# Vector-engine schedule of the attention score maxima around the per-block softmax division

A Trainium2 kernel in raw Bass, reviewed for correctness before it was run.

## The reference

~~~python
import numpy as np
import jax
import jax.numpy as jnp
def _softmax(x, axis=-1):
    return jax.nn.softmax(x, axis=axis)
def _gelu(x):
    return jax.nn.gelu(x, approximate=True)
def _silu(x):
    return jax.nn.silu(x)
def _sigmoid(x):
    return jax.nn.sigmoid(x)
def _layernorm(x, axis=-1, eps=1e-5):
    m = jnp.mean(x, axis=axis, keepdims=True)
    v = jnp.var(x, axis=axis, keepdims=True)
    return (x - m) / jnp.sqrt(v + eps)
def _scatter_add(tgt, idx, src, axis=0):
    return tgt.at[idx].add(src)
def _segment_sum(src, seg, n):
    return jax.ops.segment_sum(src, seg, n)
kernel_name = 'mk_conv_preact_d2_conv_nchw256_75f7cd'
def setup_inputs(seed: int = 0):
    np.random.seed(seed)
    _w = jnp.asarray
    def _rec_inputs():
        import jax
        import jax.numpy as jnp
        _gk = jax.random.key(seed)
        x = -0.0002928 + 1 * jax.random.normal(jax.random.fold_in(_gk, 1), (4, 256, 64, 64), jnp.float32)
        return x
    x = _rec_inputs()
    def _L0_conv_setup():
        import jax, jax.numpy as jnp
        import numpy as np
        C = 256
        CK = C // 8
        key = jax.random.key(seed)
        ks = jax.random.split(key, 7)
        sc = 0.05
        x = jax.random.normal(ks[0], (4, C, 64, 64), dtype=jnp.float32)
        Wq = jax.random.normal(ks[1], (CK, C), dtype=jnp.float32) * sc
        bq = jax.random.normal(ks[2], (CK,), dtype=jnp.float32) * sc
        Wk = jax.random.normal(ks[3], (CK, C), dtype=jnp.float32) * sc
        bk = jax.random.normal(ks[4], (CK,), dtype=jnp.float32) * sc
        Wv = jax.random.normal(ks[5], (C, C), dtype=jnp.float32) * sc
        bv = jax.random.normal(ks[6], (C,), dtype=jnp.float32) * sc
        gamma = jnp.array([0.5], dtype=jnp.float32)
        return {'x': x, 'Wq': Wq, 'bq': bq, 'Wk': Wk, 'bk': bk, 'Wv': Wv, 'bv': bv, 'gamma': gamma}
    _L0_conv_all = _L0_conv_setup()
    _L0_conv_in = {k: v for k, v in _L0_conv_all.items() if k in ('Wq', 'bq', 'Wk', 'bk', 'Wv', 'bv', 'gamma', )}
    del _L0_conv_all
    def _L1_conv_setup():
        import jax, jax.numpy as jnp
        import numpy as np
        C_MID = 32
        _ROWS = np.concatenate([np.arange(C_MID - i) + i for i in range(C_MID)])
        _COLS = np.concatenate([np.arange(C_MID - i) for i in range(C_MID)])
        def _bn_relu(y, g, b, m, v, eps=1e-05):
            inv = g / jnp.sqrt(v + eps)
            return jax.nn.relu(y * inv[:, None, None] + (b - m * inv)[:, None, None])
        key = jax.random.key(seed)
        ks = jax.random.split(key, 14)
        B, Cin, H, W = (16, 256, 64, 64)
        mid, T, Cout = (C_MID, C_MID * (C_MID + 1) // 2, 256)
        return {'x': jax.random.normal(ks[0], (B, Cin, H, W), jnp.float32), 'w1': jax.random.normal(ks[1], (mid, Cin), jnp.float32) * 0.05, 'b1': jax.random.normal(ks[2], (mid,), jnp.float32) * 0.05, 'g1': jax.random.uniform(ks[3], (mid,), jnp.float32, 0.5, 1.5), 'be1': jax.random.normal(ks[4], (mid,), jnp.float32) * 0.1, 'm1': jax.random.normal(ks[5], (mid,), jnp.float32) * 0.1, 'v1': jax.random.uniform(ks[6], (mid,), jnp.float32, 0.5, 1.5), 'w2': jax.random.normal(ks[7], (Cout, T), jnp.float32) * 0.05, 'b2': jax.random.normal(ks[8], (Cout,), jnp.float32) * 0.05, 'g2': jax.random.uniform(ks[9], (Cout,), jnp.float32, 0.5, 1.5), 'be2': jax.random.normal(ks[10], (Cout,), jnp.float32) * 0.1, 'm2': jax.random.normal(ks[11], (Cout,), jnp.float32) * 0.1, 'v2': jax.random.uniform(ks[12], (Cout,), jnp.float32, 0.5, 1.5)}
    _L1_conv_all = _L1_conv_setup()
    _L1_conv_in = {k: v for k, v in _L1_conv_all.items() if k in ('w1', 'b1', 'g1', 'be1', 'm1', 'v1', 'w2', 'b2', 'g2', 'be2', 'm2', 'v2', )}
    del _L1_conv_all
    return {
        "x": x,
        "L0_conv_Wq": _L0_conv_in["Wq"],
        "L0_conv_bq": _L0_conv_in["bq"],
        "L0_conv_Wk": _L0_conv_in["Wk"],
        "L0_conv_bk": _L0_conv_in["bk"],
        "L0_conv_Wv": _L0_conv_in["Wv"],
        "L0_conv_bv": _L0_conv_in["bv"],
        "L0_conv_gamma": _L0_conv_in["gamma"],
        "L1_conv_w1": _L1_conv_in["w1"],
        "L1_conv_b1": _L1_conv_in["b1"],
        "L1_conv_g1": _L1_conv_in["g1"],
        "L1_conv_be1": _L1_conv_in["be1"],
        "L1_conv_m1": _L1_conv_in["m1"],
        "L1_conv_v1": _L1_conv_in["v1"],
        "L1_conv_w2": _L1_conv_in["w2"],
        "L1_conv_b2": _L1_conv_in["b2"],
        "L1_conv_g2": _L1_conv_in["g2"],
        "L1_conv_be2": _L1_conv_in["be2"],
        "L1_conv_m2": _L1_conv_in["m2"],
        "L1_conv_v2": _L1_conv_in["v2"],
    }
def reference(x, L0_conv_Wq, L0_conv_bq, L0_conv_Wk, L0_conv_bk, L0_conv_Wv, L0_conv_bv, L0_conv_gamma, L1_conv_w1, L1_conv_b1, L1_conv_g1, L1_conv_be1, L1_conv_m1, L1_conv_v1, L1_conv_w2, L1_conv_b2, L1_conv_g2, L1_conv_be2, L1_conv_m2, L1_conv_v2):
    import jax
    import jax.numpy as jnp
    def _L0_conv_ref(x, Wq, bq, Wk, bk, Wv, bv, gamma):
        import jax, jax.numpy as jnp
        import numpy as np
        C = 256
        CK = C // 8
        B, Cc, H, W = x.shape
        xf = x.reshape(B, Cc, H * W)
        f = jnp.einsum('kc,bcn->bkn', Wq, xf) + bq[None, :, None]
        g = jnp.einsum('kc,bcn->bkn', Wk, xf) + bk[None, :, None]
        h = jnp.einsum('oc,bcn->bon', Wv, xf) + bv[None, :, None]
        s = jnp.einsum('bki,bkj->bij', f, g)
        beta = jax.nn.softmax(s, axis=1)
        o = jnp.einsum('bci,bij->bcj', h, beta)
        o = gamma[0] * o
        return o.reshape(B, Cc, H, W)
    def _L1_conv_ref(x, w1, b1, g1, be1, m1, v1, w2, b2, g2, be2, m2, v2):
        import jax, jax.numpy as jnp
        import numpy as np
        C_MID = 32
        _ROWS = np.concatenate([np.arange(C_MID - i) + i for i in range(C_MID)])
        _COLS = np.concatenate([np.arange(C_MID - i) for i in range(C_MID)])
        def _bn_relu(y, g, b, m, v, eps=1e-05):
            inv = g / jnp.sqrt(v + eps)
            return jax.nn.relu(y * inv[:, None, None] + (b - m * inv)[:, None, None])
        y = jnp.einsum('bchw,oc->bohw', x, w1) + b1[:, None, None]
        y = _bn_relu(y, g1, be1, m1, v1)
        yb = jnp.transpose(y, (0, 2, 3, 1))
        rows = jnp.asarray(_ROWS)
        cols = jnp.asarray(_COLS)
        packed = yb[..., rows] * yb[..., cols]
        z = jnp.einsum('bhwt,ot->bohw', packed, w2) + b2[:, None, None]
        return _bn_relu(z, g2, be2, m2, v2)
    def _gn(v, G=32, eps=1e-5):
        B_, C_, H_, W_ = v.shape
        g = v.reshape(B_, G, C_ // G, H_, W_)
        m = jnp.mean(g, axis=(2, 3, 4), keepdims=True)
        s = jnp.var(g, axis=(2, 3, 4), keepdims=True)
        return ((g - m) / jnp.sqrt(s + eps)).reshape(v.shape)
    def _ln_c(v, eps=1e-6):
        m = jnp.mean(v, axis=1, keepdims=True)
        s = jnp.var(v, axis=1, keepdims=True)
        return (v - m) / jnp.sqrt(s + eps)
    def _ln_t(v, eps=1e-5):
        m = jnp.mean(v, axis=-1, keepdims=True)
        s = jnp.var(v, axis=-1, keepdims=True)
        return (v - m) / jnp.sqrt(s + eps)
    def _to_tokens(v):
        B_, C_, H_, W_ = v.shape
        return v.reshape(B_, C_, H_ * W_).transpose(0, 2, 1)
    def _from_tokens(t, like):
        B_, C_, H_, W_ = like.shape
        return t.transpose(0, 2, 1).reshape(B_, C_, H_, W_)
    x = x + _L0_conv_ref(_gn(x), L0_conv_Wq, L0_conv_bq, L0_conv_Wk, L0_conv_bk, L0_conv_Wv, L0_conv_bv, L0_conv_gamma)
    x = x + _L1_conv_ref(_gn(x), L1_conv_w1, L1_conv_b1, L1_conv_g1, L1_conv_be1, L1_conv_m1, L1_conv_v1, L1_conv_w2, L1_conv_b2, L1_conv_g2, L1_conv_be2, L1_conv_m2, L1_conv_v2)
    return x
_drawn_inputs = setup_inputs
def setup_inputs(seed=0):
    import zlib
    import numpy as np
    out = dict(_drawn_inputs(seed))
    spreads = {}
    factors = {}
    for name, (base, spread) in spreads.items():
        noise = np.random.default_rng([zlib.crc32(name.encode()), seed]).standard_normal(out[name].shape)
        drawn = base * np.exp(spread * noise) if base else spread * noise
        out[name] = jnp.asarray(drawn.astype(out[name].dtype))
    for name, factor in factors.items():
        out[name] = (out[name] * factor).astype(out[name].dtype)
    return out
~~~

## The kernel before

This version passed the check below.

Parts that the change does not touch are left out, as marked.

~~~python
from contextlib import ExitStack
import concourse.bass as bass
from concourse import mybir
B, C, HW = 4, 256, 4096
CK = C // 8
MID = 32
PAIRS = MID * (MID + 1) // 2
P = 128
CH = 512
NCH = HW // CH
NT = HW // P
QT = CH // P
H2 = C // P
GROUP = 8
REM = PAIRS - 4 * P
W2C = 4 * P + 96
GN_EPS = 1e-5
BN_EPS = 1e-5
GN_MAX = 182.0
TINY = 1e-30
F16_TOP = 2.0 ** 15
QK_TOP = 2.0 ** 14
M_ROWS = (2.0 ** 14, 2.0 ** 3)
LO = 2.0 ** 11
EXP_SHIFT = 8.0
SLOTS = 4
LEAD = 5
V_BQ, V_BK, V_BV, V_GAMMA, V_B1, V_G1, V_BE1, V_M1, V_V1 = 0, 1, 2, 4, 5, 6, 7, 8, 9
V_B2, V_G2, V_BE2, V_M2, V_V2, V_FROW, V_N = 10, 12, 14, 16, 18, 20, 21
def build(nc, x, wq, wk, wv, w1, w2, vec, ident, gmean, sel, out):
    f32, f16 = mybir.dt.float32, mybir.dt.float16
    ACT = mybir.ActivationFunctionType
    ALU = mybir.AluOpType
    AX = mybir.AxisListType.X
    ds = bass.ds
    ctx = ExitStack()
    with ctx:
        def sb(name, shape, dt):
            return ctx.enter_context(nc.sbuf_tensor(name, shape, dt))
        def sem(name):
            return ctx.enter_context(nc.semaphore(name))
# ... lines 42 to 110 left out
        acc = [ctx.enter_context(nc.psum_tensor(f"acc{i}", [P, CH], f32)) for i in range(QT)]
        sps = [ctx.enter_context(nc.psum_tensor(f"sps{i}", [P, CH], f32)) for i in range(2)]
        tps = [ctx.enter_context(nc.psum_tensor(f"tps{i}", [P, CH], f32)) for i in range(2)]
# ... lines 114 to 166 left out
        AHEAD = 3
        LAST_PIECES = [(t, NCH - 1) for t in range(QT)] + [(QT, NCH - 2), (QT, NCH - 1)]
        FIRST_LAST = (NCH - 1) * LEAD - 1
        FIRST = 2
        NORM_AT = NCH - 4
        SPLITS = NT - QT + 1
        NLOADS = 9
        GN_STEPS = 6
        M_STEPS = 4
        xv = x.rearrange("b (h p) n -> b p h n", p=P)
        ov = out.rearrange("b (h p) n -> b p h n", p=P)
        R_BANK = [acc[1], acc[2], acc[3], tps[0], tps[1]]
        Y_BANK = acc[0]
        Z_BANK = sps
# ... lines 181 to 208 left out
            for par in range(2):
                sp.wait_ge(og_free[par], 16 * (B * NCH // 2 + 1))
        @block.vector
        def _(dve):
            V = nc.vector
            s = Steps(dve, set_dve)
            def col(k, n=1, p=P):
                return sc[0:p, k:k + n]
            def vc(k, n=1, p=P):
                return vs[0:p, k:k + n]
            carried = [0]
            def carry_wait():
                carried[0] = (carried[0] + 1) % 16
                V.memset(spare[:, carried[0]:carried[0] + 1], 0.0)
            counted = [0]
            def first_stats():
                c, h = divmod(counted[0], H2)
                counted[0] += 1
                if h == 0:
                    dve.wait_ge(x_in[c], 16)
                ins = V.bn_stats(bst[0][:, h, c], xa[:, h, c * CH:(c + 1) * CH])
                if counted[0] == H2 * NCH:
                    ins.then_inc(st_ok, 1)
            def s2(ins):
                ins.then_inc(set_dve, 1)
                s.n += 1
                if counted[0] < H2 * NCH:
                    first_stats()
                dve.wait_ge(set_dve, s.n)
            def magnitude(o, v, least, step=s):
                step(V.scalar_tensor_tensor(o, v, -1.0, v, ALU.mult, ALU.max))
                step(V.tensor_scalar(o, o, least, None, ALU.add))
            s(V.memset(gst[96:P, :], 0.0))
            mark["zeros"] = s.n
            dve.wait_ge(w_in, 16 * NLOADS)
            dve.wait_ge(set_pool, 1)
            s(V.tensor_scalar(col(K_W), vc(V_V1), BN_EPS, None, ALU.add))
            s(V.tensor_scalar(col(K_W + 1, 2), vc(V_V2, 2), BN_EPS, None, ALU.add))
            mark["variances"] = s.n
            s(V.tensor_copy(idh[:], idn[:]))
            s(V.tensor_reduce(col(K_NQ, 1, 96), wqn[:], AX, ALU.add, apply_absolute_value=True))
            s(V.tensor_reduce(col(K_NK, 1, 96), wkn[:], AX, ALU.add, apply_absolute_value=True))
            magnitude(col(K_U, 2, 96), vc(V_BQ, 2, 96), TINY)
            s(V.tensor_tensor(col(K_NQ, 2, 96), col(K_NQ, 2, 96), col(K_U, 2, 96), ALU.add))
            s(V.tensor_tensor(col(K_PR, 1, 96), col(K_NQ, 1, 96), col(K_NK, 1, 96), ALU.mult))
            mark["bounds"] = s.n
            dve.wait_ge(set_pe, 1)
            s(V.tensor_scalar(esc[:], tps[1][:, 0:1], GN_MAX ** 2 / QK_TOP ** 2, None, ALU.mult))
            s2(V.reciprocal(col(K_C2), esc[:]))
            s2(V.reciprocal(col(K_BB, 1, 96), col(K_NQ, 1, 96)))
            s2(V.scalar_tensor_tensor(col(K_T, 1, 96), col(K_NK, 1, 96), col(K_C2, 1, 96), col(K_BB, 1, 96),
                                     ALU.mult, ALU.mult))
            mark["ratio"] = s.n
            dve.wait_ge(set_pool, 3)
            s2(V.reciprocal(col(K_T, 1, 96), col(K_A, 1, 96)))
            s2(V.tensor_tensor(col(K_BB, 1, 96), col(K_T, 1, 96), col(K_C2, 1, 96), ALU.mult))
            s2(V.tensor_scalar(wqn[:], wqn[:], col(K_A, 1, 96), None, ALU.mult))
            s2(V.tensor_scalar(wkn[:], wkn[:], col(K_BB, 1, 96), None, ALU.mult))
            s2(V.tensor_tensor(bq[:], vc(V_BQ, 1, 96), col(K_A, 1, 96), ALU.mult))
            s2(V.tensor_tensor(bk[:], vc(V_BK, 1, 96), col(K_BB, 1, 96), ALU.mult))
            def moments(n, layer):
                g = Steps(dve, gn_dve, n * GN_STEPS)
                dve.wait_ge(st_ok, n + 1)
                carry_wait()
                for h in range(H2):
                    last = V.bn_aggr(bag[layer][:, h], bst[layer][:, h].rearrange("p c k -> p (c k)"))
                g(last)
                g(V.tensor_tensor(gmq[layer][:], bag[layer][:, :, 0], bag[layer][:, :, 0], ALU.mult))
                g(V.tensor_copy(gin[layer][:, :, 0], bag[layer][:, :, 0]))
                V.tensor_tensor(gin[layer][:, :, 1], bag[layer][:, :, 1], gmq[layer][:], ALU.add).then_inc(gn_in, 1)
            s2(V.tensor_reduce(col(K_RV, 2), wvn, AX, ALU.add, apply_absolute_value=True))
            s2(V.tensor_scalar(col(K_RV, 2), col(K_RV, 2), TINY, GN_MAX / F16_TOP, ALU.add, ALU.mult))
            s2(V.reciprocal(col(K_RW, 2), col(K_RV, 2)))
            for h in range(H2):
                s2(V.tensor_scalar(wvn[:, h], wvn[:, h], col(K_RW + h), None, ALU.mult))
            s2(V.tensor_scalar(vout[:], col(K_RV, 2), vc(V_GAMMA), None, ALU.mult))
            s2(V.tensor_scalar(gbv[:], vc(V_BV, 2), vc(V_GAMMA), None, ALU.mult))
            s2(V.tensor_scalar(mw[:, 4], mw[:, 0], 0.0, col(K_C2), ALU.mult, ALU.add))
            s2(V.tensor_scalar(mw[:, 4], mw[:, 4], EXP_SHIFT, None, ALU.mult))
            mark["scaled_qkv"] = s.n
            s2(V.tensor_reduce(col(K_MX, 2), w2n, AX, ALU.max, apply_absolute_value=True))
            s2(V.tensor_scalar(col(K_MX, 2), col(K_MX, 2), TINY, 2.0 ** -14, ALU.add, ALU.mult))
            s2(V.reciprocal(col(K_U, 2), col(K_MX, 2)))
            for h in range(H2):
                s2(V.tensor_scalar(w2n[:, h], w2n[:, h], col(K_U + h), None, ALU.mult))
            s2(V.tensor_reduce(col(K_RS1), w1n[:], AX, ALU.add, apply_absolute_value=True))
            s2(V.tensor_tensor(col(K_INV1), vc(V_G1), col(K_W), ALU.mult))
            s2(V.tensor_tensor(col(K_YB), col(K_RS1), col(K_INV1), ALU.mult))
            s2(V.tensor_scalar(col(K_RS1), col(K_RS1), TINY, 2.0 ** -7, ALU.add, ALU.mult))
            s2(V.reciprocal(col(K_U), col(K_RS1)))
            s2(V.tensor_scalar(w1n[:], w1n[:], col(K_U), None, ALU.mult))
            mark["scaled"] = s.n
            s2(V.tensor_tensor(col(K_T1), vc(V_B1), vc(V_M1), ALU.subtract))
            s2(V.scalar_tensor_tensor(col(K_T1), col(K_T1), col(K_INV1), vc(V_BE1), ALU.mult, ALU.add))
            magnitude(col(K_T), col(K_YB), 0.0, s2)
            s2(V.tensor_scalar(col(K_YB), col(K_T), GN_MAX, None, ALU.mult))
            magnitude(col(K_U), col(K_T1), 1e-15, s2)
            s2(V.tensor_tensor(col(K_YB), col(K_YB), col(K_U), ALU.add))
            s2(V.tensor_tensor(col(K_YB), col(K_YB), col(K_YB), ALU.mult))
            mark["squares"] = s.n
            dve.wait_ge(set_act, 1)
            V.tensor_tensor(wqT[:, 1], acc[0][:, 0:192].rearrange("p (h c) -> p h c", h=2), wqT[:, 0], ALU.subtract)
            V.tensor_tensor(wkT[:, 1], acc[1][:, 0:192].rearrange("p (h c) -> p h c", h=2), wkT[:, 0], ALU.subtract)
            s2(V.tensor_tensor(wvT[:, 1], acc[2][:].rearrange("p (h c) -> p h c", h=2), wvT[:, 0], ALU.subtract))
            mark["weights_qkv"] = s.n
            while counted[0] < H2 * NCH:
                first_stats()
            moments(0, 0)
            dve.wait_ge(set_pe, 4)
            s2(V.tensor_scalar(col(K_T), tps[1][:, 8:9], 1.0 / F16_TOP, None, ALU.mult))
            s2(V.reciprocal(col(K_A2), col(K_T)))
            mark["square"] = s.n
            s2(V.tensor_tensor(col(K_INV2, 2), vc(V_G2, 2), col(K_W + 1, 2), ALU.mult))
            s2(V.tensor_tensor(t2[:], vc(V_B2, 2), vc(V_M2, 2), ALU.subtract))
            s2(V.tensor_tensor(t2[:], t2[:], col(K_INV2, 2), ALU.mult))
            s2(V.tensor_tensor(t2[:], t2[:], vc(V_BE2, 2), ALU.add))
            s2(V.tensor_tensor(col(K_INV2, 2), col(K_INV2, 2), col(K_MX, 2), ALU.mult))
            def variance(n, layer):
                g = Steps(dve, gn_dve, n * GN_STEPS + 3)
                gs, gq, gv = gsb[layer], gmq[layer], gve[layer]
                dve.wait_ge(gn_pe, n + 1)
                g(V.tensor_copy(gs[:].rearrange("p h k -> p (h k)"), Y_BANK[:, 0:4]))
                g(V.tensor_tensor(gq[:], gs[:, :, 0], gs[:, :, 0], ALU.mult))
                g(V.tensor_tensor(gv[:], gs[:, :, 1], gq[:], ALU.subtract))
                V.tensor_scalar(gv[:], gv[:], 0.0, GN_EPS, ALU.max, ALU.add).then_inc(gn_var, 1)
            def bias(n, layer):
                dve.wait_ge(gn_pow, n + 1)
                V.scalar_tensor_tensor(nbias[layer][:], gsb[layer][:, :, 0], -1.0, rstd[layer][:], ALU.mult,
                                       ALU.mult).then_inc(gn_ok, 1)
            def normed(b, c):
                at = slice(c * CH, (c + 1) * CH)
                dve.wait_ge(xl_ok, (b * 2 + 1) * NCH + c + 1)
                for h in range(H2 if c < AHEAD else 1):
                    last = V.tensor_scalar(xn[:, c % 2, h], xs[:, h, at], rstd[1][:, h:h + 1], nbias[1][:, h:h + 1],
                                           ALU.mult, ALU.add)
                last.then_inc(xn_dve, 1)
            def first_normed(b, c):
                dve.wait_ge(xl_ok, b * (2 * NCH) + c + 1)
                for h in range(H2):
                    last = V.tensor_scalar(xn[:, c % 2, h], xa[:, h, c * CH:(c + 1) * CH], rstd[0][:, h:h + 1],
                                           nbias[0][:, h:h + 1], ALU.mult, ALU.add)
                last.then_inc(xn_first, 1)
            def first_low(b, layer):
                dve.wait_ge(xh_ok, b * (2 * NCH) + layer * NCH + 1)
                for h in range(H2):
                    last = V.tensor_tensor(xl[:, h, 0:CH], xn[:, 0, h], xh[:, h, 0:CH], ALU.subtract)
                last.then_inc(xl_ok, 1)
            def query_low(n, c):
                at = slice(c * CH, (c + 1) * CH)
                dve.wait_ge(f_hi, n + 1)
                V.scalar_tensor_tensor(fst[64:96, at], sps[0][64:96, :], bq[64:96], fst[64:96, at],
                                       ALU.add, ALU.subtract).then_inc(f_lo, 1)
            def key_low(n, c):
                at = slice(c * CH, (c + 1) * CH)
                dve.wait_ge(g_hi, n + 1)
                V.scalar_tensor_tensor(gst[32:64, at], sps[1][32:64, :], bk[32:64], gst[32:64, at],
                                       ALU.add, ALU.subtract).then_inc(g_lo, 1)
            def value_low(n, c, k):
                dve.wait_ge(h_hi, 2 * n + k + 1)
                t = c * QT + 2 * k
                V.tensor_tensor(htl[:, t:t + 2], h_bank(c, k)[:].rearrange("p (t c) -> p t c", t=2),
                                hth[:, t:t + 2, 0:C], ALU.subtract).then_inc(h_lo, 1)
            def piece_max(n, tile, c, par):
                dve.wait_ge(t_mm, n + 1)
                V.reduce_max(mx[:, ds(tile, 1), c], tps[par][:], AX).then_inc(t_free, 1)
            def tile_max(n, tile, k):
                dve.wait_ge(t_free, n + 2)
                carry_wait()
                V.tensor_reduce(nm[:, k:k + 1], mx[:, ds(tile, 1)], AX, ALU.max, negate=True).then_inc(nm_ok, 1)
            def finish_block(n, J, half_):
                dve.wait_ge(o_mm, 2 * n + half_ + 1)
                at = ds(J * CH, CH)
                V.scalar_tensor_tensor(xs[:, half_, at], tps[half_][:], vout[:, half_:half_ + 1],
                                       xa[:, half_, at], ALU.mult, ALU.add).then_inc(x1_ok, 1)
            def stats(n, J, half_):
                dve.wait_ge(x1_ok, 2 * n + half_ + 1)
                return V.bn_stats(bst[1][:, half_, ds(J, 1)].rearrange("p a k -> p (a k)"), xs[:, half_, ds(J * CH, CH)])
            def next_stats(b, c, h):
                dve.wait_ge(x_next, 16 * (b * NCH + c + 1))
                return V.bn_stats(bst[0][:, h, ds(c, 1)].rearrange("p a k -> p (a k)"), xa[:, h, ds(c * CH, CH)])
            def divide(b, J):
                n = b * NCH + J
                for j in range(QT):
                    if j + 1 < QT:
                        dve.wait_ge(acc_mm, n * (QT - 1) + j + 1)
                    else:
                        dve.wait_ge(p_free, SLOTS + (n + 1) * NT)
                    V.reciprocal(rinv[:, j:j + 1], acc[j][:, C:C + 1]).then_inc(rinv_ok, 1)
                for j in (2, 3):
                    dve.wait_ge(rinv_ok, n * QT + j + 1)
                    V.tensor_scalar(ot[:, j], acc[j][:, 0:C], rinv[:, j:j + 1], None, ALU.mult).then_inc(ot_dve, 1)
            def group(b, J, q, maxima=True, pending=True, finish=False, closing=False):
                k = J * QT + q
                T = b * (NT * NCH) + J * NT + q * 8
                N = b * (NT * NCH) + (k + LEAD) * 8
                for u in range(8):
                    dve.wait_ge(p32_ok, T + u + 1)
                    V.tensor_tensor(pl[:, u % SLOTS], p32[:, u % SLOTS], ph[:, u % SLOTS],
                                    ALU.subtract).then_inc(pl_ok, 1)
                    if closing and u == 7:
                        divide(b, J)
                    if u == 0 and pending:
                        piece_max(N - 1, k + LEAD - 1, 7, 1)
                        tile_max(N, k + LEAD - 1, (q + LEAD - 1) % QT)
                    if finish and u in (2, 3):
                        if u == 2:
                            dve.wait_ge(bv_ok, b + 1)
                        finish_block(b * NCH + J - 1, J - 1, u - 2)
                    if finish and u in (3, 4):
                        stats(b * NCH + J - 1, J - 1, u - 3)
                    if finish and u in (6, 7):
                        next_stats(b, J - 1, u - 6)
                    if maxima and u:
                        piece_max(N + u - 1, k + LEAD, u - 1, (u - 1) % 2)
            def products(n, g, par):
                rows = P if g < 4 else 96
                dve.wait_ge(sel_mm, 5 * n + g + 1)
                dve.wait_ge(y_ok, n + 1)
                V.tensor_tensor(pb[0:rows, g], ybig[0:rows, par], R_BANK[g][0:rows, :],
                                ALU.mult).then_inc(pb_ok, 1)
            def product_low(n, g):
                dve.wait_ge(qh_ok, 5 * n + g + 1)
                if g < 4:
                    V.scalar_tensor_tensor(ql[g], qh[g], -LO, pb[:, g], ALU.mult,
                                           ALU.add).then_inc(ql_ok, 1)
                else:
                    V.scalar_tensor_tensor(qh[g][64:96, :], qh[g][64:96, :], -LO, pb[64:96, g], ALU.mult,
                                           ALU.add).then_inc(ql_ok, 1)
            def y_low(n, par):
                dve.wait_ge(yh_ok, n + 1)
                V.scalar_tensor_tensor(yst[32:64, par], yst[32:64, par], -LO, ybig[32:64, par], ALU.mult,
                                       ALU.add).then_inc(yl_ok, 1)
            variance(0, 0)
            dve.wait_ge(set_act, 2)
            V.tensor_tensor(w1T[:, 1], acc[3][:, 0:256].rearrange("p (h c) -> p h c", h=2), w1T[:, 0], ALU.subtract)
            V.tensor_tensor(w2T[:, 1, 0:2], sps[0][:].rearrange("p (g c) -> p g c", g=2), w2T[:, 0, 0:2], ALU.subtract)
            V.tensor_tensor(w2T[:, 1, 2:4], sps[1][:].rearrange("p (g c) -> p g c", g=2), w2T[:, 0, 2:4], ALU.subtract)
            s(V.tensor_tensor(w2r[32:64, :], tps[0][32:64, 0:C], w2r[32:64, :], ALU.subtract))
            mark["weights"] = s.n
            bias(0, 0)
            dve.wait_ge(gn_ok, 1)
            first_normed(0, 0)
            dve.wait_ge(xn_first, 1)
            first_low(0, 0)
            first_normed(0, 1)
            dve.wait_ge(set_pool, 4)
            s(V.tensor_tensor(col(K_T), col(K_AA), col(K_AA), ALU.mult))
            s(V.reciprocal(col(K_IA), col(K_T)))
            s(V.tensor_scalar(sc2[:], col(K_INV2, 2), col(K_IA), None, ALU.mult))
            s(V.tensor_scalar(col(K_AA), col(K_AA), LO, None, ALU.mult))
            s(V.tensor_tensor(col(K_T), col(K_INV1), col(K_RS1), ALU.mult))
            s(V.tensor_tensor(s1a[:], col(K_T), col(K_AA), ALU.mult))
            s(V.tensor_tensor(t1a[:], col(K_T1), col(K_AA), ALU.mult))
            with dve.Fori(0, B) as b:
                for c in range(NCH):
                    n = b * NCH + c
                    def early(t, c=c):
                        if c and t < LEAD:
                            i = (c - 1) * LEAD + t
                            piece_max(b * (NT * NCH) + i, t, c - 1, i % 2)
                    early(0)
                    query_low(n, c)
                    early(1)
                    key_low(n, c)
                    if c < NCH - 1:
                        value_low(n, c, 0)
                    early(2)
                    if c < NCH - 1:
                        value_low(n, c, 1)
                    early(3)
                    if c < NCH - 1:
                        early(4)
                for i, (t, c) in enumerate(LAST_PIECES):
                    i += FIRST_LAST
                    piece_max(b * (NT * NCH) + i, t, c, i % 2)
                    if (t, c) == (QT - 1, NCH - 1):
                        dve.wait_ge(t_free, b * (NT * NCH) + i + 1 + 2)
                        carry_wait()
                        V.tensor_reduce(nm[:, 0:QT], mx[:, 0:QT], AX, ALU.max, negate=True).then_inc(nm_ok, QT)
                        value_low(b * NCH + NCH - 1, NCH - 1, 0)
                        value_low(b * NCH + NCH - 1, NCH - 1, 1)
                for t in range(QT, LEAD):
                    dve.wait_ge(m_rows, b * NT + t - QT + 1)
                    tile_max(b * (NT * NCH) + NCH * LEAD, t, t % QT)
                group(b, 0, 0, pending=False)
                with dve.Fori(0, NCH - 2) as J:
                    for q in (1, 2, 3):
                        group(b, J, q, closing=(q == 3))
                    group(b, J + 1, 0, finish=True)
                for q in (1, 2, 3):
                    group(b, NCH - 2, q, maxima=(q < 3), closing=(q == 3))
                group(b, NCH - 1, 0, maxima=False, pending=False, finish=True)
                for q in (1, 2, 3):
                    group(b, NCH - 1, q, maxima=False, pending=False, closing=(q == 3))
                for h in range(H2):
                    finish_block(b * NCH + NCH - 1, NCH - 1, h)
                for h in range(H2):
                    last = stats(b * NCH + NCH - 1, NCH - 1, h)
                last.then_inc(st_ok, 1)
                moments(b * 2 + 1, 1)
                variance(b * 2 + 1, 1)
                bias(b * 2 + 1, 1)
                dve.wait_ge(gn_ok, b * 2 + 2)
                normed(b, 0)
                dve.wait_ge(xn_dve, b * NCH + 1)
                first_low(b, 1)
                for c in range(1, AHEAD):
                    normed(b, c)
                y_low(b * NCH, 0)
                products(b * NCH, 0, 0)
                products(b * NCH, 1, 0)
                for c in range(NCH):
                    n = b * NCH + c
                    more = c + 1 < NCH
                    product_low(n, 0)
                    products(n, 2, c % 2)
                    product_low(n, 1)
                    products(n, 3, c % 2)
                    if more:
                        y_low(n + 1, (c + 1) % 2)
                    product_low(n, 2)
                    products(n, 4, c % 2)
                    if c == NORM_AT + 1:
                        bias(b * 2 + 2, 0)
                        dve.wait_ge(gn_ok, b * 2 + 3)
                    product_low(n, 3)
                    if more:
                        products(n + 1, 0, (c + 1) % 2)
                    product_low(n, 4)
                    if more:
                        products(n + 1, 1, (c + 1) % 2)
                    if c + AHEAD < NCH:
                        normed(b, c + AHEAD)
                    if c in (NORM_AT + 1, NORM_AT + 2):
                        first_normed(b + 1, c - NORM_AT - 1)
                    if c == 0:
                        for h in range(H2):
                            last = next_stats(b, NCH - 1, h)
                        last.then_inc(st_ok, 1)
                    if c == 1:
                        moments(b * 2 + 2, 0)
                    if c == NORM_AT:
                        variance(b * 2 + 2, 0)
        @block.gpsimd
        def _(pool):
            nc.gpsimd.memset(exps[:, 0:3], -0.5).then_inc(xl_ok, 2)
            nc.gpsimd.memset(exps[:, 3:4], 0.5).then_inc(t_free, 2)
            nc.gpsimd.memset(carrier[:], 0.0).then_inc(z_ok, 2)
            nc.gpsimd.memset(mrow[:, 0:1], 0.0).then_inc(p_free, SLOTS)
            nc.gpsimd.memset(mrow[:, 1:2], 0.0).then_inc(ot_act, 2)
            nc.gpsimd.memset(ones[:, 0:P // 4], 1.0).then_inc(ot_dve, 2)
            nc.gpsimd.memset(mrow[:, 2:QT], 0.0).then_inc(m_ok, QT)
            nc.gpsimd.memset(hth[:, :, C:C + 1], 1.0).then_inc(og_free[0], 16)
            nc.gpsimd.memset(ones[:, P // 4:P // 2], 1.0).then_inc(og_free[1], 16)
            for i in range(2):
                nc.gpsimd.memset(mw[:, i], M_ROWS[i])
                nc.gpsimd.memset(mw[:, 2 + i], 1 / M_ROWS[i])
            nc.gpsimd.memset(ones[:, P // 2:], 1.0).then_inc(set_pool, 1)
            pool.wait_ge(set_pool, 1)
            pool.wait_ge(set_dve, mark["variances"])
            nc.gpsimd.tensor_tensor(sc[:, K_W:K_W + 3], sc[:, K_W:K_W + 3], exps[:, 0:3],
                                    ALU.pow).then_inc(set_pool, 1)
            pool.wait_ge(set_dve, mark["ratio"])
            nc.gpsimd.tensor_tensor(sc[0:96, K_A:K_A + 1], sc[0:96, K_T:K_T + 1], exps[0:96, 3:4],
                                    ALU.pow).then_inc(set_pool, 1)
            pool.wait_ge(set_dve, mark["square"])
            nc.gpsimd.tensor_tensor(sc[:, K_AA:K_AA + 1], sc[:, K_A2:K_A2 + 1], exps[:, 3:4],
                                    ALU.pow).then_inc(set_pool, 1)
            def power(n, layer):
                pool.wait_ge(gn_var, n)
                nc.gpsimd.tensor_tensor(rstd[layer][:], gve[layer][:], exps[:, 0:2], ALU.pow).then_inc(gn_pow, 1)
            def low(b, layer, c):
                at = slice(c * CH, (c + 1) * CH)
                pool.wait_ge(xh_ok, (b * 2 + layer) * NCH + c + 1)
                if layer:
                    pool.wait_ge(xn_dve, b * NCH + c + 1)
                elif c < FIRST:
                    pool.wait_ge(xn_first, b * FIRST + c + 1)
                else:
                    pool.wait_ge(xn_act, b * (NCH - FIRST) + c + 1 - FIRST)
                for h in range(H2):
                    last = nc.gpsimd.tensor_tensor(xl[:, h, at], xn[:, c % 2, h], xh[:, h, at], ALU.subtract)
                last.then_inc(xl_ok, 1)
            def split_max(n, k, splits):
                pool.wait_ge(nm_ok, n + 1)
                pool.wait_ge(m_ok, n + 1)
                wide = k.stop - k.start
                step = Steps(pool, m_pool, splits * M_STEPS)
                tt = nc.gpsimd.tensor_tensor
                def wt(i):
                    return mw[:, i, 0:wide]
                step(tt(r3[:, k], nm[:, k], wt(4), ALU.add))
                step(tt(mrow[:, k, 96], r3[:, k], wt(2), ALU.mult))
                step(tt(r2[:, k], mrow[:, k, 96], wt(0), ALU.mult))
                step(tt(r1[:, k], r3[:, k], r2[:, k], ALU.subtract))
                tt(mrow[:, k, 97], r1[:, k], wt(3), ALU.mult).then_inc(m_rows, wide)
            def residual(b, c):
                pool.wait_ge(z_ok, 2 * (b * NCH + c + 2))
                pool.wait_ge(og_free[c % 2], 16 * (b * (NCH // 2) + c // 2 + 1))
                for h in range(H2):
                    last = nc.gpsimd.tensor_tensor(og[:, c % 2, h], xs[:, h, c * CH:(c + 1) * CH],
                                                   zt[:, c % 2, h], ALU.add)
                last.then_inc(res_ok, 1)
# ... lines 612 to 645 left out
        def _(act):
            A = nc.scalar.activation
# ... lines 648 to 706 left out
            def group(b, J, q, rows=True, finish=False):
                k = J * QT + q
                T = b * (NT * NCH) + J * NT + q * 8
                for u in range(8):
# ... lines 711 to 716 left out
                    if rows and u == 5:
                        act.wait_ge(m_mm, b * NT + k + LEAD)
                        A(gst[96:98, ds((k + LEAD - 1) * P, P)], tps[0][96:98, 0:P], ACT.Copy).then_inc(m_ok, 1)
            def y_out(n, par):
                act.wait_ge(y_mm, n + 1)
# ... lines 722 to 798 left out
        def _(pe):
# ... lines 800 to 871 left out
            def group(b, J, q, maxima=True, rows=True, finish=False, end=False):
                k = J * QT + q
                T = b * (NT * NCH) + J * NT + q * 8
                N = b * (NT * NCH) + (k + LEAD) * 8
                for u in range(8):
# ... lines 877 to 883 left out
                    if rows and u == 4:
                        tile = k + LEAD - 1
                        if maxima:
                            pe.wait_ge(t_free, N + u + 1)
                        pe.wait_ge(m_rows, b * NT + tile + 1)
                        mm(tps[0][:, 0:P], mrow[:, (q + LEAD - 1) % QT], idh[:], start=True,
                           stop=True).then_inc(m_mm, 1)
                    if finish and u in (2, 3):
                        n = b * NCH + J - 1
                        if maxima:
                            pe.wait_ge(t_free, N + u + 1)
                        transposed(n, u - 2)
# ... lines 896 to 905 left out
                    if finish and u in (2, 3):
                        pe.wait_ge(x1_ok, 2 * n + u - 1)
                    if maxima:
                        piece(N + u, k + LEAD, u, u % 2)
                    pe.wait_ge(pl_ok, T + u + 1)
                    for j in range(QT):
# ... lines 912 to 936 left out
            with pe.Fori(0, B) as b:
                for c in range(NCH):
                    def early(t, c=c):
                        if c and t < LEAD:
                            if t == 0:
                                pe.wait_ge(f_lo, b * NCH + c)
                                pe.wait_ge(g_lo, b * NCH + c)
                            if t == QT and c == 1:
                                pe.wait_ge(g_lo, b * NCH + 2)
                            i = (c - 1) * LEAD + t
                            piece(b * (NT * NCH) + i, t, c - 1, i % 2)
                    pe.wait_ge(xl_ok, b * (2 * NCH) + c + 3)
# ... lines 949 to 962 left out
                for i, (t, c) in enumerate(LAST_PIECES):
# ... lines 964 to 966 left out
                    piece(b * (NT * NCH) + i, t, c, i % 2)
                pe.wait_ge(t_free, b * (NT * NCH) + NCH * LEAD + 2)
                for t in range(QT):
                    pe.wait_ge(m_rows, b * NT + t + 1)
# ... lines 971 to 981 left out
                for q in (1, 2):
                    group(b, NCH - 2, q)
                group(b, NCH - 2, 3, maxima=False)
                group(b, NCH - 1, 0, maxima=False, rows=False, finish=True)
                for q in (1, 2):
                    group(b, NCH - 1, q, maxima=False, rows=False)
                group(b, NCH - 1, 3, maxima=False, rows=False, end=True)
                for h in range(H2):
                    transposed(b * NCH + NCH - 1, h)
# ... lines 991 to 1037 left out
def kernel(x, L0_conv_Wq, L0_conv_bq, L0_conv_Wk, L0_conv_bk, L0_conv_Wv, L0_conv_bv, L0_conv_gamma,
# ... lines 1039 to 1064 left out
    for k, v in ((V_BQ, L0_conv_bq), (V_BK, L0_conv_bk)):
        vec[:96, k] = np.tile(np.asarray(v), 3)
    vec[:, V_GAMMA] = np.asarray(L0_conv_gamma)[0]
    for k, v in ((V_B1, L1_conv_b1), (V_G1, L1_conv_g1), (V_BE1, L1_conv_be1), (V_M1, L1_conv_m1),
                 (V_V1, L1_conv_v1)):
        vec[:, k] = np.tile(np.asarray(v), 4)
# ... lines 1071 to 1074 left out
    arrays = {
        "x": np.ascontiguousarray(np.asarray(x).reshape(B, C, HW)),
        "wq": np.tile(np.asarray(L0_conv_Wq), (3, 1)),
        "wk": np.tile(np.asarray(L0_conv_Wk), (3, 1)),
        "wv": np.ascontiguousarray(np.asarray(L0_conv_Wv).reshape(H2, P, C).transpose(1, 0, 2)),
        "w1": np.tile(np.asarray(L1_conv_w1), (4, 1)),
# ... lines 1081 to 1087 left out
    args = [nc.dram_tensor(k, a.shape, mybir.dt.from_np(a.dtype), kind="ExternalInput").ap()
            for k, a in arrays.items()]
    args.append(nc.dram_tensor("out", (B, C, HW), mybir.dt.float32, kind="ExternalOutput").ap())
# ... lines 1091 to 1094 left out
~~~

## The change

At the end of each block `J` the vector engine runs `divide`, which waits for the last accumulating matmuls of that block. Until now the last score piece of the tile being prepared was reduced only after that, in the first step of the next group. The change reduces that piece in the closing group, ahead of `divide`, so its PSUM bank is released sooner and the tensor engine can go on with the next tile's scores. The next group, with `q == 0`, then skips that reduction and does only `tile_max`.

~~~diff
--- before.py
+++ after.py
@@ -405,11 +405,14 @@
                     dve.wait_ge(p32_ok, T + u + 1)
                     V.tensor_tensor(pl[:, u % SLOTS], p32[:, u % SLOTS], ph[:, u % SLOTS],
                                     ALU.subtract).then_inc(pl_ok, 1)
                     if closing and u == 7:
+                        if maxima:
+                            piece_max(N + 7, k + LEAD, 7, 1)
                         divide(b, J)
                     if u == 0 and pending:
-                        piece_max(N - 1, k + LEAD - 1, 7, 1)
+                        if q:
+                            piece_max(N - 1, k + LEAD - 1, 7, 1)
                         tile_max(N, k + LEAD - 1, (q + LEAD - 1) % QT)
                     if finish and u in (2, 3):
                         if u == 2:
                             dve.wait_ge(bv_ok, b + 1)
~~~

## The check

The check is the build for the chip, then a run in the instruction-level simulator with its race detector on. The run must end, and the outputs must be finite and agree with the reference within bounds. The ways it can end:

A. it passes
B. a data race: two accesses to the same memory (SBUF, PSUM or DRAM) that nothing orders, a PSUM bank conflict among them
C. a semaphore race: a wait that different increments can meet, or an increment or clear that is not ordered with a wait and can change what the wait sees
D. deadlock or hang: instructions wait on each other for ever, whether the build finds the cycle, the simulator stops, or the run times out
E. NaN or inf turns up in an output or on the way
F. wrong values: finite, but they differ from the reference by more than the check allows
G. a read of memory that was never written or still holds another tile's data, or an access out of bounds
H. the build refuses the kernel: no space, an operand or instruction that the hardware rules do not allow, or a check of the builder such as low-precision accumulation
I. the chip stops the program with an error

## The review, before the run

**Riskiest: `tps[0]`/`tps[1]`, guarded by the counter `t_free`.** PE writes score pieces alternately into the two banks. DVE reads each in `piece_max` and adds one to `t_free`.

The body of `piece` is hidden, but its guard can be read from neighbouring lines. `pe.wait_ge(t_free, N + u + 1)` precedes other uses of these banks, and `t_free` starts at 2. So piece n may be written once `t_free` is at least n+1, meaning n-1 reductions are finished. That stands for "piece n-2 has been read" only if DVE reduces pieces in ascending order.

The new call stands at `if closing and u == 7`. The reduction of piece 6 is still the last statement of the same trip: `if maxima and u: piece_max(N + u - 1, k + LEAD, u - 1, (u - 1) % 2)`. At u = 7 the DVE order is therefore `pl`, piece N+7, `divide`, piece N+6. The order is inverted.

With b=0, J=0, q=3: k=3, T=24, N=64.
- After u=6, pieces 0..69 are reduced and `t_free` = 72.
- `piece_max(71, 8, 7, 1)` needs `t_mm` >= 72. PE issues piece 71 at its u=7 once `t_free` >= 72, which holds.
- Its increment makes `t_free` = 73, while piece 70 in `tps[0]` is still unread.
- PE's next group has k=4, N=72. Its u=0 piece is number 72, into `tps[0]`, and it waits for `t_free` >= 73. That is already met.
- DVE is then in `divide`: four reciprocals and two scalings, with waits on `acc_mm`, `p_free` and `rinv_ok`. Only afterwards does it read `tps[0]` for piece 70.

Nothing orders PE's write of piece 72 after DVE's read of piece 70. PE's `pl_ok` wait for the new group comes after `piece` in PE's stream. A hidden wait on `ot_dve` or `rinv_ok` would not help, since `divide` also precedes the late read. The read's own wait, `t_mm` >= 71, is long satisfied. A PE write and a DVE read of one PSUM bank are unordered, and the Trainium skill's PSUM page makes that a collision between engines. If PE wins, `mx[:, 8, 6]` takes the maximum of tile 9, piece 0. This recurs at every closing group that has `maxima`.

**Deadlock.** PE issues piece N+7 before its `pl_ok` wait and the u=7 accumulations from `pl` that follow it. `divide` already waits for those accumulations, so the new wait needs nothing that `divide` did not need. No cycle.

**Counts.** Each piece is still reduced once. The q=3 groups in the J loop do piece 7 early, and the following `group(b, J + 1, 0, finish=True)` skips it through `if q:`. `group(b, NCH - 2, 3)` has `maxima=False`, and the next group has `pending=False`. The pending piece at q=1, 2, 3 still comes from the group before. Totals of `t_free` are unchanged.

**`tile_max`.** It waits for `t_free` >= N+2, so all eight reductions are complete before `mx` is read, in either order.

**`tps[1]`.** Piece N+9 needs `t_free` >= N+10, which comes after both reductions. Safe. The `transposed` and row-transpose uses at u=2, 3, 4 of the next group come later still.

**Semaphore identity.** After set-up every `t_free` increment comes from DVE in program order, so each wait is met by one definite increment. The increment simply certifies the wrong bank.

**Build, shapes, initialisation.** The call has the same operands and symbolic index as before. `q` is a Python integer. Nothing unwritten is read.

**Numerics.** A maximum from another tile is a softmax shift, so it may partly cancel or may push the exponent out of range. The unordered access is reported before any comparison.

Least trust: `piece_max(N + 7, k + LEAD, 7, 1)` placed ahead of the same trip's `piece_max(N + 6, ...)`.

A 3%, B 91%, C 2%, D 2%, E 0.5%, F 1%, G 0.2%, H 0.2%, I 0.1%.

Forecast: B.

## The result

The version failed with a data race.

~~~text
PsumBankConflict: PSUM bank conflict (core 0): PE WRITE(tps0) and the earlier DVE READ(tps0) both use PSUM bank 6, partitions 0-31, and nothing orders them: the earlier instruction is DVE instruction #255 and engine PE is only synchronized with DVE instructions through #254. Two engines may not access one 2048-byte PSUM bank within the same 32-partition quadrant at the same time, reads included and whether or not their bytes overlap (here partitions 0-127 on DVE and 0-127 on PE): the bank is one single-ported RAM per partition and the hardware does not arbitrate. On trn2 the NEFF runs to completion and NRT reports TRAINIUM_NC_ERROR_TYPE_PSUM_COLLISION (NRT_EXEC_COMPLETED_WITH_ERR, code 1004), a colliding read can return corrupted data and a colliding Activation or DVE write is mostly dropped; measured for every pairing of a PE write, an Activation read or write and a DVE read or write in one block, clean across quadrants and across banks. Order the two with a semaphore wait, or put them on different banks. (neuron-cc's scheduler fences such pairs, in a pass concourse does not run; Tile serializes the accesses to each PSUM bank.)
Prior Instruction I-1210 : DVE TensorReduce out=[dt.float32@mx_set:R[DVE_tmp_1215][[256, 128], [8, 1]]] in=[dt.float32@tps0_set:[[512, 128], [1, 512]]] op=AluOpType.max axis=AxisListType.X  update:S[t_free]++1
Current Instruction I-5353 :  PE Matmult out=[dt.float32@tps0_set:[[512, 128], [1, 512]]] in=[dt.float16@fst_set:[[4096, 96], [1, 512]], dt.float16@gst_set:R[PE_tmp_5351][[4096, 96], [1, 128]]] start_tensor_calc=True stop_tensor_calc=True tile_size=(128, 128) tile_position=(0, 0)  update:S[t_mm]++1
~~~

## The repair

A later version passed the same check. Against the failing version:

~~~diff
--- before.py
+++ after.py
@@ -401,33 +401,34 @@
                 k = J * QT + q
                 T = b * (NT * NCH) + J * NT + q * 8
                 N = b * (NT * NCH) + (k + LEAD) * 8
                 for u in range(8):
                     dve.wait_ge(p32_ok, T + u + 1)
                     V.tensor_tensor(pl[:, u % SLOTS], p32[:, u % SLOTS], ph[:, u % SLOTS],
                                     ALU.subtract).then_inc(pl_ok, 1)
                     if closing and u == 7:
                         if maxima:
-                            piece_max(N + 7, k + LEAD, 7, 1)
+                            for v in (6, 7):
+                                piece_max(N + v, k + LEAD, v, v % 2)
                         divide(b, J)
                     if u == 0 and pending:
                         if q:
                             piece_max(N - 1, k + LEAD - 1, 7, 1)
                         tile_max(N, k + LEAD - 1, (q + LEAD - 1) % QT)
                     if finish and u in (2, 3):
                         if u == 2:
                             dve.wait_ge(bv_ok, b + 1)
                         finish_block(b * NCH + J - 1, J - 1, u - 2)
                     if finish and u in (3, 4):
                         stats(b * NCH + J - 1, J - 1, u - 3)
                     if finish and u in (6, 7):
                         next_stats(b, J - 1, u - 6)
-                    if maxima and u:
+                    if maxima and u and not (closing and u == 7):
                         piece_max(N + u - 1, k + LEAD, u - 1, (u - 1) % 2)
             def products(n, g, par):
                 rows = P if g < 4 else 96
                 dve.wait_ge(sel_mm, 5 * n + g + 1)
                 dve.wait_ge(y_ok, n + 1)
                 V.tensor_tensor(pb[0:rows, g], ybig[0:rows, par], R_BANK[g][0:rows, :],
                                 ALU.mult).then_inc(pb_ok, 1)
             def product_low(n, g):
                 dve.wait_ge(qh_ok, 5 * n + g + 1)
~~~

## Which parts matter

Each of these was run through the same check:

- only the part of the repair at lines 410 to 410 (from `piece_max(N + 7, k + LEAD, 7, 1)`) of the failing version: failed with a data race ("RaceCondition: Single-core race (core 0) / READ(mx) without proper synchronization with prior op WRITE(mx) which is DVE instruction #256, but this READ is only synchronized with DVE instructions through #253. / Prior Instruction I-1218 : DVE TensorReduce wait:S[t_mm]>=R[DVE_tmp_1163] out=[dt.float32@mx_set:R[DVE_tmp_1171][[256, 128], [8, 1]]] in=[dt.float32@tps0_set:[[512, 128], [1, 512]]] op=AluOpType.max axis=AxisListType.X  update:S[t_free]++1")
- only the part of the repair at lines 424 to 424 (from `if maxima and u:`) of the failing version: deadlocked ("DeadlockException: Deadlock detected! / simulate(): machine quiescent with 16 timeline(s) still parked — deadlock: /   core 0 I-1228: parked on SemWait { wait: SyncWait { sync_type: semaphore, id: 136, ant_name: Some("t_free"), wait_mode: sem_ge_reg, wait_value: None, wait_reg: Some("DVE_tmp_1225") }, receive_overhead_ns: 7 }")

## Why

**The fault.** The new call under `if closing and u == 7:` runs `piece_max(N + 7, k + LEAD, 7, 1)`, then `divide`. The reduction of the piece before it is still at the bottom of the same trip: `if maxima and u: piece_max(N + u - 1, ...)`. DVE therefore reduces piece N+7 before piece N+6.

`t_free` is a bare count. PE uses it as proof that a particular bank has been read, which holds only while pieces are reduced in ascending order. The guard inside `piece` is not printed. The neighbouring `pe.wait_ge(t_free, N + u + 1)` implies that piece n waits for n+1.

**The numbers, at b=0, J=0, q=3, where N=64.**
- `t_free` starts at 2. After u=6, pieces 0 to 69 are reduced and it is 72.
- Piece 71, in `tps[1]`, raises it to 73.
- Piece 72 goes to `tps[0]` and needs 73, so the count admits it. Piece 70, also in `tps[0]`, has not been read.

**The instruction count agrees.** Counting DVE instructions from the start gives:

| Stretch | Last number |
|---|---|
| set-up, up to `Fori` over b | 103 |
| chunk loop | 167 |
| `LAST_PIECES` | 177 |
| `tile_max` of tile 4 | 179 |
| group q=0 | 194 |
| q=1 | 212 |
| q=2 | 230 |
| q=3, through u=6 | 246 |

In u=7, `pl` is #247 and piece 71 is #248. The reciprocals are #249 to #252 and the scalings #253 and #254. The late read of piece 70 is #255.

The tool names #255 as the unordered read of `tps0`, with PE synchronised through #254. Instruction #254 is the last scaling of `divide`, which increments `ot_dve`. PE was thus already ordered after `divide`, by a route that is not printed, but not after the read that follows it. The PE instruction reads `fst` and `gst` and updates `t_mm`, so it is a score piece. By the implied guard it is piece 72, because piece 74 would need `t_free` at 75, a value reached only after #255.

**The repair.** It needs both of its parts.

The loop `for v in (6, 7)` puts piece 70 before piece 71, ahead of `divide`. The value 73 then again means that `tps[0]` has been read.

The condition `not (closing and u == 7)` removes the old reduction of piece N+6. In the closing groups with `maxima=False`, that statement was already skipped.

- **First part alone.** Piece 70 is reduced twice, as #248 and again as #256, after piece 71 (#249), the reciprocals (#250 to #253) and the scalings (#254, #255). `tile_max` waits for 74, which #249 already reaches. DVE's wait on `rinv_ok` covers only up to #253, so the write of `mx` by #256 is unordered with the read. These are the numbers in that run's message.
- **Second part alone.** Piece 70 is never reduced, and `t_free` stops at 73. In DVE's stream, `tile_max` at u=0 of the next group waits for 74. The next increment, from piece 72's `piece_max` at u=1, lies later in the same stream. DVE waits for itself. The parked wait is on `t_free` through a DVE register, which fits.

Together the two parts restore the order that the count stands for, so they cure the fault rather than silence the check. The `if q:` line is unchanged. It only keeps piece 7 from being reduced again in the q=0 group.

**Not settled.** The text of the guard in `piece`, and the path by which PE learnt of #254, are in lines left out.

## On a chip

Yes, it could do harm. The Trainium skill's PSUM page says that a TensorE write and a VectorE read on one bank and quadrant at the same time are not arbitrated: the run ends with status 1004 and the read can return wrong data. If PE's write came wholly first, `mx` would hold the maximum of another tile's piece; whether the two accesses would overlap on a given run is not shown, since PE was already held back until `divide` had finished.

## The review in hindsight

The review was right in cause, place and letter. The deciding step was to treat `t_free` as a count and ask which read each value certifies: "So piece n may be written once `t_free` is at least n+1 … That stands for 'piece n-2 has been read' only if DVE reduces pieces in ascending order." It then listed the statements of the u=7 trip in order, found piece N+7 ahead of piece N+6, and put numbers to it (72, 73, piece 72 admitted while piece 70 is unread).

It also closed the escape that the run proved relevant: "A hidden wait on `ot_dve` or `rinv_ok` would not help, since `divide` also precedes the late read." The message shows PE synchronised through #254, the last scaling of `divide`, and the read is the very next DVE instruction. The unordered window therefore opens at the end of `divide`, not during it as the review's picture of DVE being "in `divide`" suggests. The hedge covers this, and the conclusion does not change.

## What to carry to other kernels

When one counting semaphore frees alternating buffers, its value tells which buffers are free only through the order in which the consumer releases them, and the producer's waits assume one such order. If a change moves one release earlier, check whether an older release is still later in the same stream, and recompute what each waited value then certifies. When a release is moved, add the early one and remove the late one together: here the duplicate raced on `mx`, and the omission left the count one short and deadlocked.
